# A change to a kernel

A Trainium2 kernel in raw Bass. Each change is traced through the code before it is run; then its result is given, and at the end why.

## The inputs

From the reference program:

~~~python
kernel_name = 'mk_xattn_seq_d1_seqx_r2_fdf5a8'
~~~

The reference program's inputs, by name, type and shape:

~~~text
x: float32 [2, 2048, 512]
ctx_1024: float32 [2, 77, 512]
mask_BxSxS2_bk0: bool [2, 2048, 77]
L0_xattn_qn_w: float32 [512]
L0_xattn_qn_b: float32 [512]
L0_xattn_cn_w: float32 [512]
L0_xattn_cn_b: float32 [512]
L0_xattn_n2_w: float32 [512]
L0_xattn_n2_b: float32 [512]
L0_xattn_q_w: float32 [512, 512]
L0_xattn_kv_w: float32 [512, 1024]
L0_xattn_proj_w: float32 [512, 512]
L0_xattn_proj_b: float32 [512]
L0_xattn_fc1_w: float32 [512, 2048]
L0_xattn_fc1_b: float32 [2048]
L0_xattn_fc2_w: float32 [2048, 512]
L0_xattn_fc2_b: float32 [512]
~~~

## The kernel

This version passes the check below. Parts that the changes do not touch are left out, as marked.

~~~python
import concourse.bass as bass
from concourse import mybir
F32 = mybir.dt.float32
F32R = mybir.dt.float32r
U8 = mybir.dt.uint8
ALU = mybir.AluOpType
ACT = mybir.ActivationFunctionType
AX = mybir.AxisListType
P = 128
EPS = 1e-5
FLT_MAX = 3.4028234663852886e38
HI, LO = 0, 1
# ... lines 13 to 16 left out
    def plus(self, d):
        return Unit(self.q + (self.u + d) // 2, (self.u + d) % 2)
    def slot(self):
        return (self.q % 2) * 2 + self.u
class Count:
    def __init__(self, nc, name, per, start=0):
        self.sem, self.per, self.start = nc.alloc_semaphore(name), per, start
    def after(self, unit, i):
        return unit.q * (2 * self.per) + (unit.u * self.per + self.start + i + 1)
    def wait(self, eng, unit, i):
        value = self.after(unit, i)
        if isinstance(value, int) and value <= self.start:
            return
        eng.wait_ge(self.sem, value)
def build_block(nc, x, ctx, mask, qn_w, qn_b, cn_w, cn_b, n2_w, n2_b, q_w, kv_w, proj_w, proj_b,
                fc1_w, fc1_b, fc2_w, fc2_b, out):
    B, N, C = x.shape
    M = ctx.shape[1]
    HID = fc1_w.shape[1]
    H = 16
    D = C // H
    SCALE = D ** -0.5
    KT = C // P
    HG = P // D
    GM = HG * M
    UT = 2
    UN = UT * P
    NU = B * N // UN
    NC = -(-GM // P)
    CH0 = [c * (GM - P) // (NC - 1) for c in range(NC)]
    CH0[-1] = GM - P
    SB = 512
    ST = SB // P
    NS = B * N // SB
    JT = HID // P
# ... lines 52 to 58 left out
    fc1_v = fc1_w.rearrange("(k p) (j n) -> j p k n", p=P, n=P)
    fc2_v = fc2_w.rearrange("(j p) n -> j p n", p=P)
    base = 16512
    top = [base]
    def at(name, shape, dt, offset=None):
        size = 1 if dt is U8 else 4
        for s in shape[1:]:
            size *= s
        if offset is None:
            offset = top[0]
            top[0] += (size + 31) // 32 * 32
# ... lines 70 to 76 stand in the diff
    region1 = top[0]
    wq = [at(f"wq{s}", [P, KT, C], F32R) for s in "hl"]
    kbd = [at(f"kbd{s}", [P, B, KT, GM], F32R) for s in "hl"]
# ... lines 80 to 82 left out
    wp = [at(f"wp{s}", [P, KT, C], F32R) for s in "hl"]
    vbd = [at(f"vbd{s}", [P, B, KT * NC, P], F32R) for s in "hl"]
    S = at("S", [P, 2, UT, H * M], F32)
    PT = [at(f"PT{s}", [P, 2, NC, UN], F32R) for s in "hl"]
# ... lines 87 to 96 left out
    kvw = at("kvw", [P, KT, 2 * C], F32)
    qraw = at("qraw", [P, KT, C], F32)
    praw = at("praw", [P, KT, C], F32)
    cx = at("cx", [P, B, C], F32)
    cxT = at("cxT", [P, KT, B, M], F32)
# ... lines 102 to 111 left out
    w1raw = at("w1raw", [P, 2, KT, P], F32)
    w2raw = at("w2raw", [P, 2, C], F32)
    hhat = at("hhat", [P, C], F32)
    fc2b = at("fc2b", [P, C], F32)
# ... lines 116 to 120 left out
    hve = at("hve", [P, 1], F32)
    hrs = at("hrs", [P, 1], F32)
# ... lines 123 to 129 left out
    w1 = at("w1", [P, JT, 2, KT, P], F32R)
# ... lines 131 to 134 left out
    assert top[0] <= region2 and max(end0, end2) <= 229344, (top[0], region2, end0, end2)
    x2 = [x2_0, x2_1]
    hT = [hT_0, hT_1]
# ... lines 138 to 144 stand in the diff
                                                      ("rows", "ctx", "kw", "vw", "qw", "pw", "projb"))
    d_vbd = [sem("d_vbd0"), sem("d_vbd1")]
    d_x = [sem("d_x0"), sem("d_x1")]
    d_mask = [sem("d_mask0"), sem("d_mask1")]
    d_x2st = sem("d_x2st")
    p_ident, p_half, p_zero, p_crs = (sem(f"p_{n}") for n in ("ident", "half", "zero", "crs"))
    t_cols, v_cols, v_cve, v_ctx, t_ctxT, v_ctxT = (sem(n) for n in
                                                    ("t_cols", "v_cols", "v_cve", "v_ctx", "t_ctxT", "v_ctxT"))
    t_keys, a_keys, v_keys, t_vals, a_vals, v_vals = (sem(n) for n in
                                                      ("t_keys", "a_keys", "v_keys", "t_vals", "a_vals", "v_vals"))
    t_qbias, v_qbias, v_wscale, a_wq, v_wq, a_wp, v_wp = (sem(n) for n in ("t_qbias", "v_qbias", "v_wscale", "a_wq",
                                                                           "v_wq", "a_wp", "v_wp"))
    def count(name, per, start=0):
        return Count(nc, name, per, start)
    t_scores = count("t_scores", UT * KT)
    v_scores = count("v_scores", UT * KT, 2)
# ... lines 161 to 177 left out
    v_q = count("v_q", UT, 2)
    v_bn, v_mv, v_veps = count("v_bn", UT), count("v_mv", UT), count("v_veps", 1)
    p_rstd = count("p_rstd", 1)
    v_xhat = count("v_xhat", UT)
    p_projb = count("p_projb", UT)
    p_neg = count("p_neg", 1)
    counts1 = [v_scores, t_probT, v_probT, t_av, t_proj, v_res, t_q, v_q]
    d_w1 = [sem("d_w1_0"), sem("d_w1_1")]
# ... lines 186 to 195 stand in the diff
    v_glo = count("v_glo", JT)
    t_fc2 = count("t_fc2", JT * ST)
    v_out = count("v_out", ST)
    p_fc2b = count("p_fc2b", ST)
    def f32(ap):
        return ap.bitcast(F32)
    def units(lo, hi, eng, body):
        with eng.Fori(lo // 2, hi // 2) as q:
            for u in range(2):
                body(Unit(q, u))
# ... lines 206 to 218 stand in the diff
        step(static(0), first=True)
        with eng.Fori(0, (NS - 2) // 2) as i:
            step(Unit(i, 1))
            step(Unit(i + 1, 0))
        step(static(NS - 1), last=True)
    last_unit = static(NU - 1)
    s_chain = sem("v_chain")
# ... lines 226 to 233 stand in the diff
        def load_x(n):
            sp.dma_start(xr[:, bass.ds(n.slot(), 1), :, :],
                         x_v[n.u][:, bass.ds(n.q, 1), :, :]).then_inc(d_x[n.u], 16)
# ... lines 237 to 253 stand in the diff
            own = 0 if c == 0 else CH0[c - 1] + P
            r0, r1 = max(h * M, own), min((h + 1) * M, CH0[c] + P)
            if r0 < r1:
                sp.dma_start(
                    f32(vbd[part][r0 - CH0[c]:r1 - CH0[c], b, :, :]).rearrange("p (g c) n -> p g c n", c=NC)[
# ... lines 259 to 264 stand in the diff
        def step(k, more=True):
            v_res.wait(sp, k, UT - 1)
            sp.dma_start(x2_units[k.u][:, bass.ds(k.q, 1), :, :],
                         xr[:, bass.ds(k.slot(), 1), :, :]).then_inc(d_x2st, 16)
            if more:
                sp.wait_ge(d_x2st, k.q * 32 + (k.u * 16 + 16))
# ... lines 271 to 286 stand in the diff
        def store_out(s):
            v_out.wait(sp, s, ST - 1)
# ... lines 289 to 310 stand in the diff
            for s in (Unit(i, 1), Unit(i + 1, 0)):
                store_out(s)
                load_x2(s.plus(2))
# ... lines 314 to 316 left out
        for t in range(ST):
            v_out.wait(sp, static(NS - 1), t)
            sp.dma_start(out_blocks[:, NS - 1, t, :], x2[(NS - 1) % 2][:, t, :]).then_inc(d_out, 16)
        sp.wait_ge(d_out, 16 * (NS - 1 + ST))
    def gpsimd_program(pool):
# ... lines 322 to 325 left out
                           pattern=[[-1, P]], channel_multiplier=1).then_inc(p_ident, 1)
        pool.wait_ge(p_half, 1)
        def power(dst, src, n):
# ... lines 329 to 341 stand in the diff
            if front:
                may_negate(k.plus(2))
            if back:
                add_projb(0)
            if front:
                negative(k.plus(2))
            if back:
                add_projb(1)
            if scores:
                n = k.plus(1)
                v_max.wait(pool, n, 1)
# ... lines 353 to 367 stand in the diff
                    v_rsum.wait(pool, n, i)
# ... lines 369 to 403 stand in the diff
            for h2 in range(2):
                for h in range(HG):
                    r = slice(h * D, (h + 1) * D)
                    i = act.activation(kbd[HI][r, :, 2 * h2:2 * h2 + 2, h * M:(h + 1) * M].rearrange("p b g m -> p g b m"),
                                       bank[4 + h2][r, 0:4 * M].rearrange("p (g b m) -> p g b m", g=2, b=B), ACT.Copy)
            i.then_inc(a_keys, 1)
        def values_hi():
            act.wait_ge(t_vals, 1)
# ... lines 412 to 420 stand in the diff
                t_q.wait(act, f.plus(-1), UT - 1)
                act.activation(xT[HI][:, :, t * P:(t + 1) * P], bA[t][:, :].rearrange("p (k n) -> p k n", k=KT),
                               ACT.Copy).then_inc(a_xT.sem, 1)
            def q_hi(h):
                t_q.wait(act, f, h)
                for m in (2 * h, 2 * h + 1):
                    i = act.activation(qT[HI][:, m, :], bA[h][:, (m % 2) * UN:(m % 2 + 1) * UN], ACT.Identity,
                                       bias=qbias[:, m:m + 1])
# ... lines 429 to 438 left out
            def av_hi(g_):
# ... lines 440 to 442 left out
                act.activation(aT[HI][:, g_, :], bV[g_ % 2][:, 0:UN], ACT.Copy).then_inc(a_av.sem, 1)
# ... lines 444 to 456 left out
            if front:
                x_hi(0)
# ... lines 459 to 513 stand in the diff
                t_proj.wait(act, last_unit, UT - 1)
# ... lines 515 to 543 stand in the diff
        i.then_inc(s_chain, 1)
        dve.wait_ge(s_chain, 1)
        for b in range(B):
            i = dve.bn_aggr(cmv[0:M, b, :], cbn[0:M, b, :])
        i.then_inc(s_chain, 1)
        dve.wait_ge(s_chain, 2)
        dve.tensor_scalar(cve[0:M, :], cmv[0:M, :, 1], EPS, None, ALU.add).then_inc(v_cve, 1)
        dve.wait_ge(t_cols, 1)
        dve.tensor_copy(cols[:, :], bank[7][:, 0:40]).then_inc(v_cols, 1)
        dve.wait_ge(v_cols, 1)
        dve.tensor_scalar(wscale[:, :], cols[:, QNW:QNW + KT], SCALE, None, ALU.mult).then_inc(v_wscale, 1)
        dve.wait_ge(p_crs, 1)
        for b in range(B):
# ... lines 557 to 577 stand in the diff
                for h in range(HG):
                    r = slice(h * D, (h + 1) * D)
                    i = dve.tensor_tensor(*(kbd[part][r, :, 2 * h2:2 * h2 + 2, h * M:(h + 1) * M].rearrange(
                        "p b g m -> p g b m") if part == LO else
                        bank[4 + h2][r, 0:4 * M].rearrange("p (g b m) -> p g b m", g=2, b=B) for part in (LO, HI)),
                        f32(kbd[HI][r, :, 2 * h2:2 * h2 + 2, h * M:(h + 1) * M]).rearrange("p b g m -> p g b m"),
                        ALU.subtract)
            i.then_inc(v_keys, 1)
        def values_lo():
            dve.wait_ge(a_vals, 1)
# ... lines 588 to 596 stand in the diff
                if i == 0:
                    p_neg.wait(dve, s, 0)
                    t_probT.wait(dve, s.plus(-2), KT * UT - 1)
                t_scores.wait(dve, s, i)
                dve.tensor_tensor(S[:, s.u, t, g_ * GM:(g_ + 1) * GM].rearrange("p (h m) -> p h m", h=HG),
                                  bS[i % 2][:, 0:GM].rearrange("p (h m) -> p h m", h=HG),
                                  negm[:, s.u, t, :].unsqueeze(1).to_broadcast([P, HG, M]),
                                  ALU.add).then_inc(v_scores.sem, 1)
            def maximum(t):
                v_scores.wait(dve, s, (t + 1) * KT - 1)
                dve.tensor_reduce(nmax[:, s.u, t, :], S[:, s.u, t, :].rearrange("p (h m) -> p h m", h=H), AX.X,
                                  ALU.max, negate=True).then_inc(v_max.sem, 1)
            def x_lo(t):
                a_xT.wait(dve, f, t)
                v = slice(t * P, (t + 1) * P)
                dve.tensor_tensor(xT[LO][:, :, v], bA[t][:, :].rearrange("p (k n) -> p k n", k=KT),
                                  f32(xT[HI][:, :, v]), ALU.subtract).then_inc(v_xT.sem, 1)
# ... lines 614 to 632 left out
            def exp_sum():
                a_exp.wait(dve, s, 0)
                dve.tensor_reduce(esum[:, s.u, 1, :], S[:, s.u, 1, :].rearrange("p (h m) -> p h m", h=H), AX.X,
                                  ALU.add).then_inc(v_esum.sem, 1)
# ... lines 637 to 642 left out
            def stats():
                dve.wait_ge(d_x[n.u], n.q * 16 + 16)
                for t in range(UT):
                    dve.bn_stats(bnst[:, t, :], xr[:, bass.ds(n.slot(), 1), t, :]).then_inc(v_bn.sem, 1)
            def variance():
# ... lines 648 to 650 left out
                dve.tensor_scalar(veps[:, :], mv[:, :, 1], EPS, None, ALU.add).then_inc(v_veps.sem, 1)
            def normed():
                p_rstd.wait(dve, n, 0)
                for t in range(UT):
                    t_xT.wait(dve, n.plus(-1), t)
                    dve.tensor_scalar(xhat[:, t:t + 1, :], xr[:, bass.ds(n.slot(), 1), t, :], mv[:, t, 0:1],
                                      rstd[:, t:t + 1], ALU.subtract, ALU.mult).then_inc(v_xhat.sem, 1)
            def residual(t):
                t_proj.wait(dve, b, t)
# ... lines 660 to 719 stand in the diff
                q_lo(1)
# ... lines 721 to 749 stand in the diff
                              ALU.subtract).then_inc(v_w2, 1)
        def h_stats(n, t):
            if t == 0:
                dve.wait_ge(d_x2[n.u], n.q * 16 + 16)
            dve.bn_stats(hbn[:, :], x2[n.u][:, t, :]).then_inc(v_hbn.sem, 1)
        def h_variance(n, t):
            dve.bn_aggr(hmv[:, :], hbn[:, :]).then_inc(v_hmv.sem, 1)
            v_hmv.wait(dve, n, t)
            dve.tensor_scalar(hve[:, :], hmv[:, 1:2], EPS, None, ALU.add).then_inc(v_hve.sem, 1)
        def h_normed(n, t):
            p_hrs.wait(dve, n, t)
            t_hT.wait(dve, n, t - 1)
            dve.tensor_scalar(hhat[:, :], x2[n.u][:, t, :], hmv[:, 0:1], hrs[:, 0:1], ALU.subtract,
                              ALU.mult).then_inc(v_hhat.sem, 1)
        def h_norm(n, t):
            h_stats(n, t)
            v_hbn.wait(dve, n, t)
            h_variance(n, t)
            h_normed(n, t)
# ... lines 769 to 776 stand in the diff
                t_fc2.wait(dve, n, (JT - 1) * ST + t)
# ... lines 778 to 786 stand in the diff
                dve.tensor_copy(gT[HI][:, j % 4, :], g[:, :]).then_inc(v_ghi.sem, 1)
                norming = not last and j in NORMS
                if norming:
                    h_stats(s.plus(1), NORMS.index(j))
                    v_hbn.wait(dve, s.plus(1), NORMS.index(j))
# ... lines 792 to 800 stand in the diff
                if not last and j - 2 in NORMS:
                    h_lo(s.plus(1), NORMS.index(j - 2))
                if norming:
                    h_variance(s.plus(1), NORMS.index(j))
# ... lines 805 to 809 left out
    def tensor_program(pe):
        pe.wait_ge(d_rows, 16 * 7)
        pe.wait_ge(p_ident, 2)
        pe.transpose(bank[7][:, 0:40], rows[:, :], ident[0:40, 0:40]).then_inc(t_cols, 1)
# ... lines 814 to 817 left out
        i.then_inc(t_ctxT, 1)
        def q_bias():
            pe.wait_ge(v_cols, 1)
# ... lines 821 to 831 stand in the diff
                    i = pe.matmul(bank[4 + g_ // 2][:, (g_ % 2) * B * M:(g_ % 2 + 1) * B * M],
# ... lines 833 to 848 stand in the diff
                if i == 0:
                    v_q.wait(pe, s, UT - 1)
                v_scores.wait(pe, s, i - 2)
                for n, (w, d) in enumerate(PRODUCTS):
                    mm = pe.matmul(bS[i % 2][:, 0:GM], qT[d][:, g_, t * P:(t + 1) * P], kbd[w][:, s.u, g_, :],
                                   start=(n == 0), stop=(n == 2))
                mm.then_inc(t_scores.sem, 1)
# ... lines 856 to 861 stand in the diff
            def q(m):
                if m == 0:
                    v_xT.wait(pe, f, UT - 1)
                n = 0
                for c in range(KT):
                    for w, d in PRODUCTS:
                        mm = pe.matmul(bA[m // 2][:, (m % 2) * UN:(m % 2 + 1) * UN], wq[w][:, c, m * P:(m + 1) * P],
                                       xT[d][:, c, :], start=(n == 0), stop=(n == 3 * KT - 1))
                        n += 1
                if m % 2:
                    mm.then_inc(t_q.sem, 1)
            def prob_T(g_):
                for t in range(UT):
# ... lines 875 to 878 left out
                    for c in range(NC):
                        r = g_ * GM + CH0[c]
                        mm = pe.transpose(bT[i % 2][:, c * P:(c + 1) * P], S[:, b.u, t, r:r + P], ident[:, :])
                    mm.then_inc(t_probT.sem, 1)
            def av(g_):
# ... lines 884 to 889 left out
                for c in range(NC):
                    for w, d in PRODUCTS:
                        mm = pe.matmul(bV[g_ % 2][:, 0:UN], vbd[w][:, b.u, g_ * NC + c, :], PT[d][:, g_ % 2, c, :],
                                       start=(n == 0), stop=(n == 3 * NC - 1))
                        n += 1
                mm.then_inc(t_av.sem, 1)
            def proj(t):
                n = 0
                for c in range(KT):
                    if t == 0 and c in (0, KT - 1):
                        v_av.wait(pe, b, KT - 2 + (c > 0))
                    for w, d in PRODUCTS:
                        mm = pe.matmul(bV[t][:, :], aT[d][:, c, t * P:(t + 1) * P], wp[w][:, c, :],
# ... lines 903 to 912 stand in the diff
                for g_ in range(KT):
# ... lines 914 to 922 stand in the diff
                score(1, 0)
# ... lines 924 to 991 stand in the diff
                n = 0
                for c in range(KT):
                    for w, d in PRODUCTS:
                        mm = pe.matmul(bF[j % 2][:, :], w1[:, j, w, c, :], hT[s.u][d][:, c, :],
                                       start=(n == 0), stop=(n == 3 * KT - 1))
                        n += 1
                mm.then_inc(t_fc1.sem, 1)
            def fc2(n, j):
                if first:
                    pe.wait_ge(v_w2, j + 1)
                v_glo.wait(pe, n, j)
                for t in range(ST):
                    if j == 0:
                        v_out.wait(pe, n.plus(-1), t)
                    for i, (w, d) in enumerate(PRODUCTS):
                        mm = pe.matmul(bC[t][:, :], gT[d][:, j % 4, t * P:(t + 1) * P], w2[:, j, w, :],
                                       start=(j == 0 and i == 0), stop=(j == JT - 1 and i == 2))
                    mm.then_inc(t_fc2.sem, 1)
            if first:
# ... lines 1011 to 1018 stand in the diff
                    fc2(s.plus(-1), JT - 2 + j)
                if not last and j - 1 in NORMS:
                    h_T(s.plus(1), NORMS.index(j - 1))
            if first:
                pe.wait_ge(v_w2, JT)
# ... lines 1024 to 1049 left out
~~~

## The check

Each version is built for the chip and then run in the instruction-level simulator with its race detector on. The run must end, and the outputs must be finite and agree with the reference within bounds. A version can fail by a data race, a semaphore race, a deadlock, NaN or inf, wrong values, a read of memory that it has not written, or a refusal by the build. The simulator fills memory that was never written with NaN and refuses most reads of bytes that still belong to an earlier tile.

## Change 1, to the kernel above

~~~diff
--- before.py
+++ after.py
@@ -70,7 +70,6 @@
         return nc.alloc_sbuf_tensor_at(name, shape, dt, offset=offset)
     ident = at("ident", [P, P], F32)
     cols = at("cols", [P, 40], F32)
-    fc1_bias = at("fc1_bias", [P, JT], F32)
     qbias = at("qbias", [P, KT], F32)
     mhalf = at("mhalf", [P, 4], F32)
     wscale = at("wscale", [P, KT], F32)
@@ -138,7 +137,7 @@
     QNW, QNB, CNW, CNB, N2W, N2B, F1B = (4 * i for i in range(7))
     bank = [nc.alloc_psum_tensor(f"bank{i}", [P, 512], F32) for i in range(8)]
     bA, bS, bT, bV = bank[0:2], bank[2:4], bank[4:6], bank[6:8]
-    bC, bF, bX, bB = [bank[i] for i in (0, 1, 6, 7)], bank[2:4], bank[4], bank[5]
+    bC, bF, bX = [bank[i] for i in (0, 1, 6, 7)], bank[2:4], bank[4]
     def sem(name):
         return nc.alloc_semaphore(name)
     d_rows, d_ctx, d_kw, d_vw, d_qw, d_pw, d_projb = (sem(f"d_{n}") for n in
@@ -186,10 +185,10 @@
     d_w2 = [sem("d_w2_0"), sem("d_w2_1")]
     d_fc2b, d_out = sem("d_fc2b"), sem("d_out")
     d_x2 = [sem("d_x2_0"), sem("d_x2_1")]
-    t_bias, v_bias, a_w1, v_w1, a_w2, v_w2 = (sem(n) for n in ("t_bias", "v_bias", "a_w1", "v_w1", "a_w2", "v_w2"))
+    a_w1, v_w1, a_w2, v_w2 = (sem(n) for n in ("a_w1", "v_w1", "a_w2", "v_w2"))
     v_hbn, v_hmv, v_hve = count("v_hbn", ST), count("v_hmv", ST), count("v_hve", ST)
     p_hrs, v_hhat = count("p_hrs", ST), count("v_hhat", ST)
-    t_hT, a_hT, v_hT = count("t_hT", ST), count("a_hT", ST), count("v_hT", ST)
+    t_hT, a_hy, a_hT, v_hT = count("t_hT", ST), count("a_hy", ST), count("a_hT", ST), count("v_hT", ST)
     t_fc1 = count("t_fc1", JT)
     a_gelu = count("a_gelu", JT)
     v_ghi = count("v_ghi", JT)
@@ -206,13 +205,16 @@
     def static(n):
         return Unit(n // 2, n % 2)
     LOOP = (0, (NU - 4) // 2 * 2)
+    NORM2 = {NU - 4: (None, 0), NU - 3: (None, 1), NU - 2: (2, 3)}
+    W1_AHEAD = 4
     def pipeline(eng, step):
         step(static(-3), norm=True)
-        step(static(-2), front=True, norm=True, keys_too=True)
-        step(static(-1), scores=True, front=True, norm=True, values_too=True)
+        step(static(-2), front=True, norm=True, prep="q")
+        step(static(-1), scores=True, front=True, norm=True, prep="scores")
         units(*LOOP, eng, lambda k: step(k, back=True, scores=True, front=True, norm=True))
         for n in range(LOOP[1], NU):
-            step(static(n), back=True, scores=n + 1 < NU, front=n + 2 < NU, norm=n + 3 < NU, tail=n == NU - 1)
+            step(static(n), back=True, scores=n + 1 < NU, front=n + 2 < NU, norm=n + 3 < NU,
+                 norm2=NORM2.get(n, (None, None)), split=n == NU - 1)
     NORMS = [5 + 2 * t for t in range(ST)]
     assert NORMS[-1] + 2 < JT
     def blocks(eng, step):
@@ -226,8 +228,6 @@
     v_zero = sem("v_zero")
     p_less = count("p_less", 1)
     v_esum = count("v_esum", 1)
-    def bias_bank(j):
-        return bF[j] if j < 2 else bB
     def h_bank(n, t):
         return bank[t % 2] if isinstance(n.q, int) and n.q == 0 and n.u == 0 else bX
     def sync_program(sp):
@@ -237,17 +237,16 @@
         def load_mask(n):
             sp.dma_start(mask_in[:, n.u:n.u + 1, :, :],
                          mask_v[n.u][:, bass.ds(n.q, 1), :, :]).then_inc(d_mask[n.u], 16)
-        load_x(static(0))
         for i, v in enumerate((qn_w, qn_b, cn_w, cn_b, n2_w, n2_b)):
             sp.dma_start(rows[4 * i:4 * i + 4, :], v.rearrange("(k p) -> k p", p=P)).then_inc(d_rows, 16)
         sp.dma_start(rows[24:40, :], fc1_b.rearrange("(k p) -> k p", p=P)).then_inc(d_rows, 16)
-        load_x(static(1))
+        load_x(static(0))
         load_mask(static(0))
         load_mask(static(1))
         sp.dma_start(projb[:, :], proj_b.rearrange("(a c) -> a c", a=1).to_broadcast([P, C])).then_inc(d_projb, 16)
-        for n in (2, 3):
-            sp.wait_ge(d_x[n % 2], 16)
-            load_x(static(n))
+        sp.wait_ge(d_x[0], 16)
+        load_x(static(1))
+        load_x(static(2))
         sp.wait_ge(v_vals, 1)
         sp.wait_ge(p_zero, 2)
         for part, b, h, c in ((part, b, h, c) for b in range(B) for part in (HI, LO) for h in range(HG) for c in range(NC)):
@@ -259,6 +258,8 @@
                         :, :, c, h * D:(h + 1) * D],
                     f32(vtok[part][r0 - h * M:r1 - h * M, b, :]).rearrange("p (g n) -> p g n", g=KT)[
                         :, :, h * D:(h + 1) * D]).then_inc(d_vbd[b], 16)
+        sp.wait_ge(d_x[1], 16)
+        load_x(static(3))
         for n in (2, 3):
             p_neg.wait(sp, static(n - 2), 0)
             load_mask(static(n))
@@ -271,16 +272,14 @@
                 load_x(k.plus(4))
                 load_mask(k.plus(4))
         units(0, NU - 4, sp, step)
-        def load_w(j, which):
-            b = j % 2
-            if which == 1:
-                if j >= 2:
-                    sp.wait_ge(v_w1, j - 1)
-                sp.dma_start(w1raw[:, b, :, :], fc1_v[j]).then_inc(d_w1[b], 16)
-            else:
-                if j >= 2:
-                    sp.wait_ge(v_w2, j - 1)
-                sp.dma_start(w2raw[:, b, :], fc2_v[j]).then_inc(d_w2[b], 16)
+        def load_w1(j):
+            if j >= 2:
+                sp.wait_ge(v_w1, j - 1)
+            sp.dma_start(w1raw[:, j % 2, :, :], fc1_v[j]).then_inc(d_w1[j % 2], 16)
+        def load_w2(j):
+            if j >= 2:
+                sp.wait_ge(v_w2, j - 1)
+            sp.dma_start(w2raw[:, j % 2, :], fc2_v[j]).then_inc(d_w2[j % 2], 16)
         def load_x2(s):
             sp.dma_start(x2[s.u][:, :, :].unsqueeze(1),
                          x2_blocks[:, bass.ds(s.q * 2 + s.u, 1), :, :]).then_inc(d_x2[s.u], 16)
@@ -289,22 +288,23 @@
             sp.dma_start(out_blocks[:, bass.ds(s.q * 2 + s.u, 1), :, :],
                          x2[s.u][:, :, :].unsqueeze(1)).then_inc(d_out, 16)
             sp.wait_ge(d_out, s.q * 32 + (s.u * 16 + 16))
-        step(static(NU - 4), more=False)
         load_x2(static(0))
         sp.dma_start(fc2b[:, :], fc2_b.rearrange("(a c) -> a c", a=1).to_broadcast([P, C])).then_inc(d_fc2b, 16)
         for j in range(2):
-            load_w(j, 1)
-            load_w(j, 2)
-        for n in range(NU - 3, NU):
+            load_w1(j)
+            load_w2(j)
+        for n in range(NU - 4, NU - 1):
             step(static(n), more=False)
+        for j in range(2, W1_AHEAD + 2):
+            load_w1(j)
+        step(static(NU - 1), more=False)
         t_proj.wait(sp, last_unit, UT - 1)
         sp.wait_ge(d_x2st, 16 * NU)
-        load_w(2, 1)
-        load_w(2, 2)
         load_x2(static(1))
-        for j in range(3, JT):
-            load_w(j, 1)
-            load_w(j, 2)
+        for j in range(2, JT):
+            load_w2(j)
+            if j + W1_AHEAD < JT:
+                load_w1(j + W1_AHEAD)
         store_out(static(0))
         load_x2(static(2))
         with sp.Fori(0, (NS - 2) // 2 - 1) as i:
@@ -329,13 +329,16 @@
             return pool.tensor_tensor(dst, src, mhalf[0:n, 0:src.shape[1]], ALU.pow)
         pool.wait_ge(v_cve, 1)
         power(crs[0:M, :], cve[0:M, :], M).then_inc(p_crs, 1)
+        for t in vbd:
+            pool.memset(f32(t[:, :, :, :]).rearrange("p a b c -> p (a b c)"), 0.0).then_inc(p_zero, 1)
         def may_negate(n):
             pool.wait_ge(d_mask[n.u], n.q * 16 + 16)
             v_scores.wait(pool, n.plus(-2), UT * KT - 1)
         def negative(n):
             pool.tensor_scalar(negm[:, n.u, :, :], mask_in[:, n.u, :, :], -FLT_MAX, 1.0, ALU.mult,
                                ALU.mult).then_inc(p_neg.sem, 1)
-        def step(k, back=False, scores=False, front=False, norm=False, keys_too=False, values_too=False, tail=False):
+        def step(k, back=False, scores=False, front=False, norm=False, prep=None,
+                 norm2=(None, None), split=False):
             def add_projb(t):
                 v = xr[:, bass.ds(k.slot(), 1), t, :]
                 pool.tensor_tensor(v, v, projb[:, :].unsqueeze(1), ALU.add).then_inc(p_projb.sem, 1)
@@ -353,15 +356,14 @@
                 v = S[:, n.u, 1, :].rearrange("p (h m) -> p h m", h=H)
                 pool.tensor_tensor(v, v, nmax[:, n.u, 1, :].unsqueeze(2).to_broadcast([P, H, M]),
                                    ALU.add).then_inc(p_less.sem, 1)
+            for t in norm2:
+                if t is not None:
+                    h_norm(static(0), t)
             if norm:
                 n = k.plus(3)
                 v_veps.wait(pool, n, 0)
                 v_xhat.wait(pool, n.plus(-1), UT - 1)
                 power(rstd[:, :], veps[:, :], P).then_inc(p_rstd.sem, 1)
-                if isinstance(k.q, int) and k.q == -2:
-                    for t in vbd:
-                        pool.memset(f32(t[:, :, :, :]).rearrange("p a b c -> p (a b c)"), 0.0).then_inc(p_zero, 1)
-                    pool.wait_ge(d_projb, 16)
             if scores:
                 n = k.plus(1)
                 for i, t in enumerate((1, 0)):
@@ -369,35 +371,28 @@
                     v = S[:, n.u, t, :].rearrange("p (h m) -> p h m", h=H)
                     pool.tensor_tensor(v, v, rsum[:, n.u, t, :].unsqueeze(2).to_broadcast([P, H, M]),
                                        ALU.mult).then_inc(p_prob.sem, 1)
+            if prep == "scores":
+                pool.wait_ge(d_projb, 16)
+        def h_norm(n, t):
+            v_hve.wait(pool, n, t)
+            power(hrs[:, :], hve[:, :], P).then_inc(p_hrs.sem, 1)
+            if isinstance(n.q, int) and n.q == 0 and n.u == 0 and t == 0:
+                pool.wait_ge(d_fc2b, 16)
+            v_hhat.wait(pool, n, t)
+            v = x2[n.u][:, t, :]
+            pool.tensor_tensor(v, v, fc2b[:, :], ALU.add).then_inc(p_fc2b.sem, 1)
         pipeline(pool, step)
         def step2(s, first=False, last=False):
-            def norm(n, t):
-                v_hve.wait(pool, n, t)
-                power(hrs[:, :], hve[:, :], P).then_inc(p_hrs.sem, 1)
-            def bias(n, t):
-                v_hhat.wait(pool, n, t)
-                v = x2[n.u][:, t, :]
-                pool.tensor_tensor(v, v, fc2b[:, :], ALU.add).then_inc(p_fc2b.sem, 1)
-            if first:
-                pool.wait_ge(d_fc2b, 16)
-                for t in range(ST):
-                    norm(s, t)
-                    bias(s, t)
             for j in range(JT):
                 if not last and j in NORMS:
-                    norm(s.plus(1), NORMS.index(j))
-                    bias(s.plus(1), NORMS.index(j))
+                    h_norm(s.plus(1), NORMS.index(j))
         blocks(pool, step2)
     def scalar_program(act):
         act.dma_start(cx[0:M, :, :], ctx.rearrange("b m c -> m b c")).then_inc(d_ctx, 16)
+        act.dma_start(kvw[:, :, C:2 * C], kv_w[:, C:2 * C].rearrange("(k p) n -> p k n", p=P)).then_inc(d_vw, 16)
+        act.dma_start(kvw[:, :, 0:C], kv_w[:, 0:C].rearrange("(k p) n -> p k n", p=P)).then_inc(d_kw, 16)
         act.dma_start(qraw[:, :, :], q_w.rearrange("(k p) n -> p k n", p=P)).then_inc(d_qw, 16)
-        act.dma_start(kvw[:, :, 0:C], kv_w[:, 0:C].rearrange("(k p) n -> p k n", p=P)).then_inc(d_kw, 16)
-        act.dma_start(kvw[:, :, C:2 * C], kv_w[:, C:2 * C].rearrange("(k p) n -> p k n", p=P)).then_inc(d_vw, 16)
         act.dma_start(praw[:, :, :], proj_w.rearrange("(k p) n -> p k n", p=P)).then_inc(d_pw, 16)
-        act.wait_ge(v_wscale, 1)
-        act.wait_ge(d_qw, 16)
-        for k in range(KT):
-            act.activation(wq[HI][:, k, :], qraw[:, k, :], ACT.Copy, scale=wscale[:, k:k + 1]).then_inc(a_wq, 1)
         def keys_hi():
             act.wait_ge(t_keys, 1)
             act.wait_ge(v_zero, 2)
@@ -412,9 +407,14 @@
             for b in range(B):
                 i = act.activation(vtok[HI][0:M, b, :], bank[6 + b][0:M, :], ACT.Copy)
             i.then_inc(a_vals, 1)
-            act.wait_ge(d_pw, 16)
-            act.activation(wp[HI][:, :, :], praw[:, :, :], ACT.Copy).then_inc(a_wp, 1)
-        def step(k, back=False, scores=False, front=False, norm=False, keys_too=False, values_too=False, tail=False):
+        values_hi()
+        act.wait_ge(v_wscale, 1)
+        act.wait_ge(d_qw, 16)
+        for k in range(KT):
+            act.activation(wq[HI][:, k, :], qraw[:, k, :], ACT.Copy, scale=wscale[:, k:k + 1]).then_inc(a_wq, 1)
+        keys_hi()
+        def step(k, back=False, scores=False, front=False, norm=False, prep=None,
+                 norm2=(None, None), split=False):
             b, s, f = k, k.plus(1), k.plus(2)
             def x_hi(t):
                 t_xT.wait(act, f, t)
@@ -459,55 +459,56 @@
                 x_hi(1)
             if back:
                 prob_hi(0)
-            if tail:
+            if split:
                 w1_hi(0)
             if back:
                 prob_hi(1)
-            if tail:
-                h_hi(static(0), 0)
+            if split:
+                w1_hi(1)
+            if norm2[0] is not None:
+                h_hi(static(0), norm2[0])
             if scores:
                 exps(0, 0, 4)
+            if prep == "q":
+                act.wait_ge(v_qbias, 1)
             if front:
                 q_hi(0)
             if back:
                 av_hi(0)
                 prob_hi(2)
-            if tail:
-                h_hi(static(0), 1)
             if scores:
                 exps(0, 4, 8)
             if back:
                 av_hi(1)
                 prob_hi(3)
-            if tail:
-                h_hi(static(0), 2)
+            if split:
+                w1_hi(2)
             if scores:
                 exps(0, 8, 11)
             if back:
                 av_hi(2)
-            if tail:
-                h_hi(static(0), 3)
             if scores:
                 exp_all(1)
             if front:
                 q_hi(1)
             if back:
                 av_hi(3)
-            if values_too:
-                values_hi()
+            if prep == "scores":
+                act.wait_ge(d_pw, 16)
+                act.activation(wp[HI][:, :, :], praw[:, :, :], ACT.Copy).then_inc(a_wp, 1)
             if scores:
                 exps(0, 11, 16)
-            if keys_too:
-                keys_hi()
+            if norm2[1] is not None:
+                h_hi(static(0), norm2[1])
+            if split:
+                w1_hi(3)
         def w1_hi(j):
             act.wait_ge(d_w1[j % 2], 16 * (j // 2) + 16)
             if j == 0:
                 t_scores.wait(act, last_unit, UT * KT - 1)
-            if j == JT - 3:
+            if j == W1_AHEAD:
                 t_proj.wait(act, last_unit, UT - 1)
-            for k in range(KT):
-                i = act.activation(w1[:, j, HI, k, :], w1raw[:, j % 2, k, :], ACT.Copy, scale=cols[:, N2W + k:N2W + k + 1])
-            i.then_inc(a_w1, 1)
+            act.activation(w1[:, j, HI, :, :], w1raw[:, j % 2, :, :], ACT.Copy).then_inc(a_w1, 1)
         def w2_hi(j):
             act.wait_ge(d_w2[j % 2], 16 * (j // 2) + 16)
             if j == 0:
@@ -515,29 +516,35 @@
             act.activation(w2[:, j, HI, :], w2raw[:, j % 2, :], ACT.Copy).then_inc(a_w2, 1)
         def h_hi(n, t):
             t_hT.wait(act, n, t)
+            for k in range(KT):
+                v = h_bank(n, t)[:, k * P:(k + 1) * P]
+                i = act.activation(v, v, ACT.Identity,
+                                   bias=cols[:, N2B + k:N2B + k + 1], scale=cols[:, N2W + k:N2W + k + 1])
+            i.then_inc(a_hy.sem, 1)
+            a_hy.wait(act, n, t)
             act.activation(hT[n.u][HI][:, :, t * P:(t + 1) * P],
                            h_bank(n, t)[:, :].rearrange("p (k n) -> p k n", k=KT), ACT.Copy).then_inc(a_hT.sem, 1)
         pipeline(act, step)
         def step2(s, first=False, last=False):
             if first:
-                w1_hi(1)
                 w2_hi(0)
-                w2_hi(1)
             for j in range(JT):
                 t_fc1.wait(act, s, j)
                 v_glo.wait(act, s, j - 1)
-                act.activation(g[:, :], bF[j % 2][:, :], ACT.Gelu, bias=fc1_bias[:, j:j + 1]).then_inc(a_gelu.sem, 1)
-                if first and j + 2 < JT:
-                    w1_hi(j + 2)
-                    w2_hi(j + 2)
+                act.activation(g[:, :], bF[j % 2][:, :], ACT.Gelu, bias=cols[:, F1B + j:F1B + j + 1]).then_inc(a_gelu.sem, 1)
+                if first and j + W1_AHEAD < JT:
+                    w1_hi(j + W1_AHEAD)
+                if first and j + 1 < JT:
+                    w2_hi(j + 1)
                 if not last and j - 1 in NORMS:
                     h_hi(s.plus(1), NORMS.index(j - 1))
         blocks(act, step2)
     def vector_program(dve):
         for c in counts1:
             dve.sem_inc(c.sem, c.start)
-        for t in kbd:
-            dve.memset(f32(t[:, :, :, :]).rearrange("p a b c -> p (a b c)"), 0.0).then_inc(v_zero, 1)
+        def zero_keys(part):
+            dve.memset(f32(kbd[part][:, :, :, :]).rearrange("p a b c -> p (a b c)"), 0.0).then_inc(v_zero, 1)
+        zero_keys(HI)
         dve.wait_ge(d_ctx, 16)
         for b in range(B):
             i = dve.bn_stats(cbn[0:M, b, :], cx[0:M, b, :])
@@ -557,21 +564,23 @@
             i = dve.tensor_scalar(cx[0:M, b, :], cx[0:M, b, :], cmv[0:M, b, 0:1], crs[0:M, b:b + 1],
                                   ALU.subtract, ALU.mult)
         i.then_inc(v_ctx, 1)
+        dve.wait_ge(t_ctxT, 1)
+        for b in range(B):
+            for k in range(KT):
+                i = dve.tensor_scalar(cxT[:, k, b, :], bank[2 + b][:, k * M:(k + 1) * M],
+                                      cols[:, CNW + k:CNW + k + 1], cols[:, CNB + k:CNB + k + 1], ALU.mult, ALU.add)
+        i.then_inc(v_ctxT, 1)
+        zero_keys(LO)
         def q_weights():
-            dve.wait_ge(t_ctxT, 1)
-            for b in range(B):
-                for k in range(KT):
-                    i = dve.tensor_scalar(cxT[:, k, b, :], bank[2 + b][:, k * M:(k + 1) * M],
-                                          cols[:, CNW + k:CNW + k + 1], cols[:, CNB + k:CNB + k + 1], ALU.mult, ALU.add)
-            i.then_inc(v_ctxT, 1)
             dve.wait_ge(v_wscale, 1)
             for k in range(KT):
                 dve.wait_ge(a_wq, k + 1)
                 i = dve.scalar_tensor_tensor(out=wq[LO][:, k, :], in0=qraw[:, k, :], scalar=wscale[:, k:k + 1],
                                              in1=f32(wq[HI][:, k, :]), op0=ALU.mult, op1=ALU.subtract)
             i.then_inc(v_wq, 1)
+        def q_bias():
             dve.wait_ge(t_qbias, 1)
-            dve.tensor_scalar(qbias[:, :], bank[6][:, 0:KT], SCALE, None, ALU.mult).then_inc(v_qbias, 1)
+            dve.tensor_scalar(qbias[:, :], bank[2][:, 0:KT], SCALE, None, ALU.mult).then_inc(v_qbias, 1)
         def keys_lo():
             dve.wait_ge(a_keys, 1)
             for h2 in range(2):
@@ -588,9 +597,11 @@
             for b in range(B):
                 i = dve.tensor_tensor(vtok[LO][0:M, b, :], bank[6 + b][0:M, :], f32(vtok[HI][0:M, b, :]), ALU.subtract)
             i.then_inc(v_vals, 1)
+        def proj_weights():
             dve.wait_ge(a_wp, 1)
             dve.tensor_tensor(wp[LO][:, :, :], praw[:, :, :], f32(wp[HI][:, :, :]), ALU.subtract).then_inc(v_wp, 1)
-        def step(k, back=False, scores=False, front=False, norm=False, keys_too=False, values_too=False, tail=False):
+        def step(k, back=False, scores=False, front=False, norm=False, prep=None,
+                 norm2=(None, None), split=False):
             b, s, f, n = k, k.plus(1), k.plus(2), k.plus(3)
             def masked(t, g_):
                 i = t * KT + g_
@@ -660,60 +671,63 @@
                 p_projb.wait(dve, b, t)
                 v = xr[:, bass.ds(b.slot(), 1), t, :]
                 dve.tensor_tensor(v, bV[t][:, :].unsqueeze(1), v, ALU.add).then_inc(v_res.sem, 1)
-            if keys_too:
+            if prep == "q":
+                values_lo()
                 q_weights()
-            if front:
-                x_lo(0)
+                keys_lo()
             if scores:
                 masked(0, 0)
                 masked(0, 1)
             if front:
+                x_lo(0)
                 x_lo(1)
+            if prep == "q":
+                q_bias()
             if scores:
                 masked(0, 2)
                 masked(0, 3)
             if back:
                 prob_lo(0)
-            if tail:
-                h_norm(static(0), 0)
+            if split:
                 w1_lo(0)
+            if norm2[0] is not None:
+                h_norm(static(0), norm2[0])
             if scores:
                 masked(1, 0)
                 masked(1, 1)
                 maximum(0)
             if back:
                 prob_lo(1)
-            if tail:
-                h_lo(static(0), 0)
-                h_norm(static(0), 1)
+            if split:
+                w1_lo(1)
+            if norm2[0] is not None:
+                h_lo(static(0), norm2[0])
             if scores:
                 masked(1, 2)
                 masked(1, 3)
                 maximum(1)
+            if norm2[1] is not None:
+                h_stats(static(0), norm2[1])
             if back:
                 av_lo(0)
                 prob_lo(2)
-            if tail:
-                h_lo(static(0), 1)
-                h_norm(static(0), 2)
+            if norm2[1] is not None:
+                v_hbn.wait(dve, static(0), norm2[1])
+                h_variance(static(0), norm2[1])
             if front:
                 q_lo(0)
             if back:
                 av_lo(1)
                 prob_lo(3)
-            if tail:
-                h_lo(static(0), 2)
-                h_norm(static(0), 3)
+            if split:
+                w1_lo(2)
+            if norm2[1] is not None:
+                h_normed(static(0), norm2[1])
             if norm:
                 stats()
+                v_bn.wait(dve, n, UT - 1)
             if back:
                 av_lo(2)
-            if tail:
-                h_lo(static(0), 3)
-            if norm:
-                v_bn.wait(dve, n, UT - 1)
-            if scores:
-                exp_sum()
             if norm:
                 variance()
             if front:
@@ -721,29 +735,26 @@
             if back:
                 av_lo(3)
             if scores:
+                exp_sum()
                 recip(1)
-            if values_too:
-                values_lo()
+            if prep == "scores":
+                proj_weights()
             if norm:
                 normed()
             if back:
                 residual(0)
             if scores:
                 recip(0)
+            if norm2[1] is not None:
+                h_lo(static(0), norm2[1])
+            if split:
+                w1_lo(3)
             if back:
                 residual(1)
-            if keys_too:
-                keys_lo()
         def w1_lo(j):
-            dve.wait_ge(t_bias, j + 1)
-            dve.tensor_tensor(fc1_bias[:, j:j + 1], bias_bank(j)[:, j:j + 1], cols[:, F1B + j:F1B + j + 1],
-                              ALU.add).then_inc(v_bias, 1)
             dve.wait_ge(a_w1, j + 1)
-            for k in range(KT):
-                i = dve.scalar_tensor_tensor(out=w1[:, j, LO, k, :], in0=w1raw[:, j % 2, k, :],
-                                             scalar=cols[:, N2W + k:N2W + k + 1], in1=f32(w1[:, j, HI, k, :]),
-                                             op0=ALU.mult, op1=ALU.subtract)
-            i.then_inc(v_w1, 1)
+            dve.tensor_tensor(w1[:, j, LO, :, :], w1raw[:, j % 2, :, :], f32(w1[:, j, HI, :, :]),
+                              ALU.subtract).then_inc(v_w1, 1)
         def w2_lo(j):
             dve.wait_ge(a_w2, j + 1)
             dve.tensor_tensor(w2[:, j, LO, :], w2raw[:, j % 2, :], f32(w2[:, j, HI, :]),
@@ -769,8 +780,7 @@
         def h_lo(n, t):
             a_hT.wait(dve, n, t)
             v = slice(t * P, (t + 1) * P)
-            dve.tensor_tensor(hT[n.u][LO][:, :, v], h_bank(n, t)[:, :].rearrange("p (k n) -> p k n", k=KT),
-                              f32(hT[n.u][HI][:, :, v]), ALU.subtract).then_inc(v_hT.sem, 1)
+            dve.tensor_tensor(hT[n.u][LO][:, :, v], h_bank(n, t)[:, :].rearrange("p (k n) -> p k n", k=KT), f32(hT[n.u][HI][:, :, v]), ALU.subtract).then_inc(v_hT.sem, 1)
         pipeline(dve, step)
         def step2(s, first=False, last=False):
             def output(n, t):
@@ -778,9 +788,7 @@
                 p_fc2b.wait(dve, n, t)
                 dve.tensor_tensor(x2[n.u][:, t, :], bC[t][:, :], x2[n.u][:, t, :], ALU.add).then_inc(v_out.sem, 1)
             if first:
-                w1_lo(1)
                 w2_lo(0)
-                w2_lo(1)
             for j in range(JT):
                 a_gelu.wait(dve, s, j)
                 t_fc2.wait(dve, s, (j - 3) * ST - 1)
@@ -792,9 +800,10 @@
                 v_ghi.wait(dve, s, j)
                 dve.tensor_tensor(gT[LO][:, j % 4, :], g[:, :], f32(gT[HI][:, j % 4, :]),
                                   ALU.subtract).then_inc(v_glo.sem, 1)
-                if first and j + 2 < JT:
-                    w1_lo(j + 2)
-                    w2_lo(j + 2)
+                if first and j + W1_AHEAD < JT:
+                    w1_lo(j + W1_AHEAD)
+                if first and j + 1 < JT:
+                    w2_lo(j + 1)
                 if not first and j == 1:
                     for t in range(ST):
                         output(s.plus(-1), t)
@@ -821,11 +830,10 @@
             pe.wait_ge(d_qw, 16)
             for m in range(KT):
                 for k in range(KT):
-                    i = pe.matmul(bank[6][:, m:m + 1], qraw[:, k, m * P:(m + 1) * P], cols[:, QNB + k:QNB + k + 1],
+                    i = pe.matmul(bank[2][:, m:m + 1], qraw[:, k, m * P:(m + 1) * P], cols[:, QNB + k:QNB + k + 1],
                                   start=(k == 0), stop=(k == KT - 1))
             i.then_inc(t_qbias, 1)
         def keys():
-            pe.wait_ge(v_ctxT, 1)
             pe.wait_ge(d_kw, 16)
             for g_ in range(KT):
                 for k in range(KT):
@@ -833,16 +841,17 @@
                                   kvw[:, k, g_ * P:(g_ + 1) * P], cxT[:, k, :, :].rearrange("p b m -> p (b m)"),
                                   start=(k == 0), stop=(k == KT - 1))
             i.then_inc(t_keys, 1)
-            pe.wait_ge(v_keys, 1)
         def values():
+            pe.wait_ge(v_cols, 1)
+            pe.wait_ge(v_ctxT, 1)
             pe.wait_ge(d_vw, 16)
-            pe.wait_ge(v_qbias, 1)
             for b in range(B):
                 for k in range(KT):
                     i = pe.matmul(bank[6 + b][0:M, :], cxT[:, k, b, :], kvw[:, k, C:2 * C],
                                   start=(k == 0), stop=(k == KT - 1))
             i.then_inc(t_vals, 1)
-        def step(k, back=False, scores=False, front=False, norm=False, keys_too=False, values_too=False, tail=False):
+        def step(k, back=False, scores=False, front=False, norm=False, prep=None,
+                 norm2=(None, None), split=False):
             b, s, f = k, k.plus(1), k.plus(2)
             def score(t, g_):
                 i = t * KT + g_
@@ -856,6 +865,8 @@
             def x_T(t):
                 v_xhat.wait(pe, f, t)
                 v_q.wait(pe, f.plus(-1), t)
+                if t == 0 and norm2 == NORM2[NU - 3]:
+                    v_hT.wait(pe, static(0), 0)
                 for c in range(KT):
                     mm = pe.transpose(bA[t][:, c * P:(c + 1) * P], xhat[:, t, c * P:(c + 1) * P], ident[:, :])
                 mm.then_inc(t_xT.sem, 1)
@@ -903,10 +914,12 @@
                                        start=(n == 0), stop=(n == 3 * KT - 1))
                         n += 1
                 mm.then_inc(t_proj.sem, 1)
+            if prep == "scores":
+                pe.wait_ge(v_keys, 1)
             if front:
                 x_T(0)
                 x_T(1)
-            if keys_too:
+            if prep == "q":
                 q_bias()
                 pe.wait_ge(v_wq, 1)
             if scores:
@@ -914,9 +927,8 @@
                     score(0, g_)
             if back:
                 prob_T(0)
-            if tail:
-                bias(0)
-                bias(1)
+            if norm2[0] is not None:
+                h_T(static(0), norm2[0])
             if front:
                 q(0)
             if scores:
@@ -924,68 +936,51 @@
                 score(1, 1)
             if back:
                 prob_T(1)
-            if tail:
-                h_T(static(0), 0)
             if front:
                 q(1)
             if scores:
                 score(1, 2)
                 score(1, 3)
-            if values_too:
-                values()
             if back:
                 av(0)
                 prob_T(2)
-            if tail:
-                h_T(static(0), 1)
             if front:
                 q(2)
             if back:
                 av(1)
                 prob_T(3)
-            if tail:
-                h_T(static(0), 2)
-            if back:
                 av(2)
-            if tail:
-                h_T(static(0), 3)
             if front:
                 q(3)
             if back:
                 av(3)
+            if norm2[1] is not None:
+                h_T(static(0), norm2[1])
+            if back:
                 proj(0)
                 proj(1)
-            if keys_too:
-                keys()
-            if values_too:
+            if prep == "scores":
                 pe.wait_ge(v_vals, 1)
                 pe.wait_ge(v_wp, 1)
                 for b in range(B):
                     pe.wait_ge(d_vbd[b], 16 * 12)
-        def bias(j):
-            pe.wait_ge(d_w1[j % 2], 16 * (j // 2) + 16)
-            if j == 0:
-                v_scores.wait(pe, last_unit, UT * KT - 1)
-            if j >= 2:
-                pe.wait_ge(v_bias, j)
-            for k in range(KT):
-                mm = pe.matmul(bias_bank(j)[:, j:j + 1], w1raw[:, j % 2, k, :], cols[:, N2B + k:N2B + k + 1],
-                               start=(k == 0), stop=(k == KT - 1))
-            mm.then_inc(t_bias, 1)
         def h_T(n, t):
             v_hhat.wait(pe, n, t)
-            v_hT.wait(pe, n, t - (1 if h_bank(n, t) is bX else 2))
+            if h_bank(n, t) is bX:
+                v_hT.wait(pe, n, t - 1)
+            else:
+                v_hT.wait(pe, n, t - 2)
+                v_q.wait(pe, last_unit.plus(-1) if t == 0 else last_unit, t % 2)
             for c in range(KT):
                 mm = pe.transpose(h_bank(n, t)[:, c * P:(c + 1) * P], hhat[:, c * P:(c + 1) * P], ident[:, :])
             mm.then_inc(t_hT.sem, 1)
-        pe.wait_ge(v_cols, 1)
+        values()
+        keys()
         pipeline(pe, step)
         def step2(s, first=False, last=False):
             def fc1(j):
                 if first:
                     pe.wait_ge(v_w1, j + 1)
-                    if j == 0:
-                        pe.wait_ge(v_bias, 2)
                 if j == 0:
                     v_hT.wait(pe, s, ST - 1)
                 a_gelu.wait(pe, s, j - 2)
@@ -1011,8 +1006,6 @@
                 v_res.wait(pe, last_unit, UT - 1)
             for j in range(JT):
                 fc1(j)
-                if first and j + 2 < JT:
-                    bias(j + 2)
                 if j >= 2:
                     fc2(s, j - 2)
                 elif not first:
~~~

### Trace

1. Hunks in order.
- Allocation: `fc1_bias` and `bB` go; later offsets shift down 64 bytes.
- Semaphores: `t_bias`, `v_bias` go; `a_hy` is new.
- `pipeline`: `NORM2` spreads block 0's four norms over units NU-4..NU-2; `prep` and `split` replace the old flags.
- SP: load order of x, w1, w2, x2 changes; `W1_AHEAD = 4`.
- Pool: vbd memset is earlier; `h_norm` enters `step`; the `d_projb` wait moves.
- ACT: values, wq and keys run before the pipeline; `h_hi` applies N2W/N2B in place in PSUM; the gelu bias is read from `cols`.
- DVE: ctxT evacuation is earlier, q bias reads bank 2, and norm work is placed in `step`.
- PE: values/keys come first, `bias` is removed, and `h_T` and `x_T` gain waits.

2. Allocation and constants. The gelu bias `cols[:, F1B + j:F1B + j + 1]` covers columns 24..39 of a 40-column tile (JT=16 from `rows[24:40]`). `cols` is written once, before `v_cols`. In range.

3. Setup banks. `values()` waits `v_cols` (bank 7 read out) and `v_ctxT` (banks 2 and 3 read out, cxT written), then writes banks 6 and 7; `keys()` writes 4 and 5. `q_bias` writes bank 2 after those waits. Could `score(0, 0)` of unit 0 overwrite bank 2 before DVE reads the bias? `v_qbias` releases ACT's `q_hi`, which leads to `q_lo` and `v_q`, and `v_q.wait(pe, s, UT - 1)` holds the score. Closed. `v_keys` is waited at the head of the `prep == "scores"` step, before banks 4/5 are reused and kbd is read; `v_vals` and `v_wp` at its end.

4. Setup order. In step -2 DVE runs `values_lo`, `q_weights`, `keys_lo`, `x_lo`, `q_bias`. ACT runs `values_hi`, wq, `keys_hi`, `x_hi`, waits `v_qbias`, then `q_hi`. PE runs values, keys, `x_T`, `q_bias`, then waits `v_wq`. Each wait has a producer earlier in the other queues, so there is no cycle. `zero_keys(LO)` precedes the pipeline, so `v_zero` reaches 2 for `keys_hi`.

5. SP setup. `d_x[0] >= 16` precedes load 2, and `d_x[1] >= 16` precedes load 3, so no two x loads share a semaphore in flight. Unit 1 is loaded before `v_vals` is waited, so DVE's `stats` in step -2 can proceed. `d_projb` is waited in step -1, ahead of the first `add_projb` in step 0.

6. `h_hi` in PSUM. ACT reads and writes its own fp32 bank; the copy waits `a_hy`, and `h_lo` waits `a_hT`. The Trainium skill's PSUM page allows ScalarE 4-byte writes to PSUM. Legal.

7. Banks 0/1 for block 0. At NU-4, t=0 uses bank 0 after `v_q` of NU-2, half 0. At NU-3, `x_T(0)` waits `v_hT(static(0), 0)`, so bank 0 is free. t=1 goes to bank 1 after `v_q(last_unit, 1)`. t=2 and t=3 wait on `v_hT` 0 and 1. Sound.

8. Removed `bias(0)` carried `v_scores.wait(pe, last_unit, ...)` ahead of bank 2's reuse by `fc1(0)`. Is that order lost? `fc1(0)` waits `v_w1 >= 1`, incremented by `w1_lo(0)` in step NU-1, after DVE's `maximum` waited those same `v_scores`. Order kept.

9. w1 and w2 traffic. `load_w1(5)` needs `v_w1 >= 4`, given by `w1_lo(3)`, which sits before `residual(1)` in step NU-1; `load_w1(3)` needs `w1_lo(1)`. In block 0, `load_w1(6)` needs `w1_lo(4)` at j=0, ahead of its use at j=2. No cycle. Slots w1 0..3 occupy 4 × 4096 = 16384 bytes, exactly wq, which is free by then; j=4 waits `t_proj`. The lines placing x2_0 and hT_0 are left out.

10. Norm 0 in step NU-4, norm2 = (None, 0). DVE runs `maximum(0)`, `maximum(1)`, then `h_stats`, `h_variance`, `h_normed`. Pool runs `v_max.wait(pool, n, 1)`, the subtraction, then `h_norm(static(0), 0)`. By the time DVE waits `p_hrs`, both maxima are issued, so Pool can reach the power. Step NU-3 with (None, 1) has the same form. `p_hrs` then stands at 2.

11. Norm 2 in step NU-2, norm2 = (2, 3). `scores=n + 1 < NU` gives NU-1 < NU, true. DVE order here: `masked(0, 0..3)`, `prob_lo(0)`, `h_norm(static(0), 2)`, and only then `masked(1, 0)`, `masked(1, 1)`, `maximum(0)`, ..., `maximum(1)`. The first-position norm runs whole: its `h_normed` executes `p_hrs.wait(dve, n, t)` with t=2, value 0·8 + (0 + 0 + 2 + 1) = 3.

12. Who raises `p_hrs` to 3? Only Pool's `h_norm(static(0), 2)`, through `power(hrs...)`. In Pool's step the loop `for t in norm2:` stands after the `scores` block, which starts `v_max.wait(pool, n, 1)` with n = NU-1. That needs `maximum(1)` of unit NU-1.

13. Can that maximum have been issued earlier? `maximum(t)` is called only under `if scores` with s = k+1, so unit NU-1's calls are in DVE's step NU-2, after the blocked `h_norm`. `v_max` is not in `counts1`, so the printed pre-increment loop does not raise it early. Its declaration is left out, but `maximum` is the only printed increment, and each step gives two.

14. The cycle: DVE waits for `p_hrs` = 3 from Pool; Pool waits for the last unit's `v_max` from DVE, which lies behind DVE's own wait. Each engine's waits block its program order, so no schedule escapes. Norm 3 lies in the second position, after the maxima, and would have been fine.

15. Weighing. The setup, bank reuse and weight loads hold in the printed lines. The cycle in step NU-2 is certain on every schedule. The forecast is that the run stops with DVE and Pool waiting on each other, before any output is complete.

Verdict before the run: it deadlocks (chance of passing: 3 in 100).

### Result

The version deadlocked.

~~~text
DeadlockException: Deadlock detected!
simulate(): machine quiescent with 29 timeline(s) still parked — deadlock:
  core 0 I-1092: parked on SemWait { wait: SyncWait { sync_type: semaphore, id: 143, ant_name: Some("t_probT"), wait_mode: sem_ge_imm, wait_value: Some(116), wait_reg: None }, receive_overhead_ns: 8 }
  core 0 I-2312: parked on SemWait { wait: SyncWait { sync_type: semaphore, id: 179, ant_name: Some("p_hrs"), wait_mode: sem_ge_imm, wait_value: Some(3), wait_reg: None }, receive_overhead_ns: 11 }
  core 0 I-261: parked on SemWait { wait: SyncWait { sync_type: semaphore, id: 150, ant_name: Some("v_res"), wait_mode: sem_ge_imm, wait_value: Some(32), wait_reg: None }, receive_overhead_ns: 0 }
[cut]
~~~

## Trying a fix

Steps 11 to 14 found this fault: the parked `p_hrs` wait for 3 is DVE's `h_normed` for norm 2. Pool must serve `norm2[0]` ahead of its `v_max` wait, matching DVE's order, and keep `norm2[1]` behind it. The `t_probT` and `v_res` waits are likely downstream.

~~~diff
--- before.py
+++ after.py
@@ -351,4 +351,6 @@
             if back:
                 add_projb(1)
+            if norm2[0] is not None:
+                h_norm(static(0), norm2[0])
             if scores:
                 n = k.plus(1)
@@ -357,7 +359,6 @@
                 pool.tensor_tensor(v, v, nmax[:, n.u, 1, :].unsqueeze(2).to_broadcast([P, H, M]),
                                    ALU.add).then_inc(p_less.sem, 1)
-            for t in norm2:
-                if t is not None:
-                    h_norm(static(0), t)
+            if norm2[1] is not None:
+                h_norm(static(0), norm2[1])
             if norm:
                 n = k.plus(3)
~~~

Pool now raises `p_hrs` to 3 needing only `v_hve` and `v_hhat` of norm 2, which DVE gives before `maximum(0)`. Norms 0, 1 and 3 keep their place, and counts and space are unchanged. `h_T(static(0), 2)` needs `v_hT` and `v_q` from earlier steps. The main risk is the unrun part: the split weight loads in step NU-1, and overlays on left-out lines. A pass is likely. Chance of passing: 82 in 100.

The patched version passed the check.

The pass confirms that the cycle is gone and that no second fault shows under this check; the patched version was not run on a chip. The patch cures the fault and keeps every norm in the step the change chose. It puts Pool's subtraction for the last unit behind norm 2. One sentence of the try needs a correction: raising `p_hrs` to 3 does not need norm 2's `v_hhat`. It needs `v_hve`; DVE raises `v_hhat` only after its `p_hrs` wait, and Pool waits for it before the `fc2b` addition. Moving only DVE's `h_norm(static(0), norm2[0])` behind `maximum(1)` would not be a cure. DVE's `h_lo(static(0), norm2[0])` and PE's `h_T(static(0), norm2[0])`, which stands ahead of `score(1, 0)`, both depend on that norm, and `maximum(1)` lies behind both of them.

## Why change 1 failed

The deciding rule comes from the code: each engine's waits block its own program order, so two engines deadlock when each one's wait stands ahead of the increment that the other is waiting for. Before the change, DVE ran these norms only under `tail`, in a step without `scores`, and Pool ran them in `step2` after the whole pipeline, so no maximum lay behind them. A chip would hang too (not run): the Trainium skill's page on debugging hangs lists unsatisfiable dependencies or semaphore waits as a usual cause.

The trace in hindsight. Steps 11 to 14 decided it, and they hold: the full norm at DVE's first position, the value it waits for, Pool's loop behind `v_max`, and the closed cycle. Step 9 rested on left-out lines for the placement of w1 over wq, though its sizes recount correctly (4 × 4096 = 16384). Step 13 noted that the declaration of `v_max` is unseen. The patched version changes nothing but the place of Pool's first-position norm, so the doubts closed in steps 3 to 9 raised no failure under this check.

To carry over. When work shared by two engines is spread over pipeline steps, compare its position with the other cross-engine waits in each engine's program, slot by slot; here the first-slot norm stood before the maxima on DVE but after the wait for them on Pool.
